# A change to a kernel

A Trainium2 kernel in raw Bass. Each change is traced through the code before it is run; then its result is given, and at the end why.

## The inputs

From the reference program:

~~~python
kernel_name = 'mk_prb_d1_jaxref_r8_b5fa3d'
~~~

The reference program's inputs, by name, type and shape:

~~~text
L0_attn_x: float32 [16, 256, 256]
L0_attn_gamma: float32 [256]
L0_attn_beta: float32 [256]
L0_attn_W1: float32 [128, 256]
L0_attn_b1: float32 [128]
L0_attn_W2: float32 [64, 128]
L0_attn_b2: float32 [64]
L0_attn_W3: float32 [1, 64]
L0_attn_b3: float32 [1]
L0_attn_Wqkv: float32 [192, 256]
L0_attn_bqkv: float32 [192]
L0_attn_Wout: float32 [256, 64]
L0_attn_bout: float32 [256]
L0_ffn_router: float32 [256, 8]
L0_ffn_w_up_gate: float32 [8, 256, 352]
L0_ffn_w_down: float32 [8, 176, 256]
L0_ffn_shared_w_up_gate: float32 [256, 1408]
L0_ffn_shared_w_down: float32 [704, 256]
~~~

## The kernel

This version passes the check below. Parts that the changes do not touch are left out, as marked.

~~~python
import concourse.bass as bass
from concourse import mybir
from contextlib import ExitStack
def lsn_attention_moe_block(
    nc: bass.Bass,
    x_d: bass.AP,
    gamma_d: bass.AP,
    beta_d: bass.AP,
    w1t_d: bass.AP,
    b1_d: bass.AP,
    w2t_d: bass.AP,
    b2_d: bass.AP,
# ... lines 13 to 20 left out
    wdn_d: bass.AP,
# ... lines 22 to 24 left out
):
# ... lines 26 to 31 left out
    ds = bass.ds
    P = 128
    NB, S, D = x_d.shape
    DC = D // P
    NT = NB * S // P
    HALVES = S // P
    F1, G2 = w2t_d.shape
    KD = woutt_d.shape[0]
    HEADS, HD = 32, KD // 32
    TOPK = max(1, int(S * 0.1))
    ROUNDS = (TOPK + 7) // 8
    EPS = 1e-5
    SCALE = float(HD) ** -0.5
    E = router_d.shape[1]
    TOKENS = NB * S
    CAP = -(-TOKENS * 2 * 5 // (E * 4))
    SLOTS = E * CAP
    I = wdn_d.shape[1]
    TAIL = 64
    IM = I - TAIL
    J = swdn_d.shape[0]
    JC = (J - TAIL) // P
# ... lines 54 to 56 left out
    STEPS = P // STEP_ROWS
    BSTEPS = HALVES * STEPS
# ... lines 59 to 64 left out
    CT = 4
    NCH = NT // CT
    BEHIND = 3
    XE = 4
    IDLE = 1200
    RING = 4
    AHEAD = 2
# ... lines 72 to 74 left out
    slot_dram = nc.dram_tensor("slot_inputs", (SLOTS, D), f32, kind="Internal").ap()
    xn_dram = nc.dram_tensor("xn_rows", (P, TOKENS // P, D), f32, kind="Internal").ap()
    yslot_dram = nc.dram_tensor("slot_outputs", (SLOTS, D), f32, kind="Internal").ap()
    ctx = ExitStack()
    with ctx:
        def sb(name, shape, dt=f32):
            return ctx.enter_context(nc.sbuf_tensor(name, shape, dt))
        def sem(name):
            return ctx.enter_context(nc.semaphore(name))
# ... lines 84 to 101 left out
        slot_put = sb("slot_put", [P, NT * 2], u32)
# ... lines 103 to 106 left out
        def halves(name, n, *dims):
            pair = []
            for half in ("high", "low"):
# ... lines 110 to 115 left out
        def part(n, *dims):
            at = taken[0]
            taken[0] = at + n
            assert taken[0] <= ARENA
            view = arena[:, at:at + n]
# ... lines 121 to 131 left out
        kvg = part(2 * TOPK * 2 * KD, 2, TOPK)
        prod_at = taken[0]
        prod = part(TOPK * KD).rearrange("p (h r d) -> p h r d", h=HEADS, r=TOPK)
        taken[0] = prod_at
        pv = part(TOPK * KD).rearrange("p (h r d) -> p h r d", h=HEADS, r=TOPK)
        pexp = part(TOPK * HEADS, HEADS)
        sums = arena[:, taken[0]:taken[0] + KD + HEADS]
        sc = part(TOPK * HEADS, HEADS)
# ... lines 140 to 158 left out
        zeros = part(SLOTS // P * D // NB)
        idle_cols = part(IDLE)
        assert taken[0] <= attn_base
        taken[0] = attn_base
        w1t = part(DC * F1, DC)
        wqkvt = part(DC * 3 * KD, DC)
        bqkv = part(3 * KD)
        xn1s = part(HALVES * D, HALVES)
        xn2s = part(HALVES * D, HALVES)
        xT1s = part(DC * S, DC)
        xn2T = part(DC * S, DC)
        stats = part(2 * HALVES * 6, 2, HALVES)
        mv = part(2 * HALVES * 2, 2, HALVES)
        veps = part(2 * HALVES, 2)
# ... lines 173 to 182 stand in the diff
        assert taken[0] <= prod_at + TOPK * (KD + 2 * HEADS)
        taken[0] = attn_base + TOPK * 2 * KD
        logits = part(NT * E, NT)
        best = part(NT * E, NT)
        besti = part(NT * E, NT).bitcast(u32)
        expert = part(NT * 2, NT)
        dlog = part(NT)
        edlog = part(NT)
        eden = part(NT)
        hot = [part(NT * E, NT) for _ in range(2)]
        hots = part(NT * E, NT)
# ... lines 194 to 201 left out
        assert taken[0] <= attn_base + 2 * TOPK * 2 * KD
        taken[0] = 0
        xe = [part(2 * D, 2) for _ in range(XE)]
        wug_r, wdn_r, wug, wdn = [], [], [], []
        for i in range(2):
            wug_r.append(halves(f"wug{i}", DC * 2 * I, DC, 2 * I))
            wug.append(under(DC * 2 * I, DC))
            wdn_r.append(halves(f"wdn{i}", 2 * D, 2, D))
            wdn.append(under(2 * D, 2))
        assert taken[0] <= 2 * TOKENS
        xTe_r = [halves(f"xTe{i}", DC * 256, DC, 256) for i in range(AHEAD + 1)]
        sge = [part(2 * 256, 2) for _ in range(2)]
        hTe_r = [halves(f"hTe{i}", 2 * 256, 2, 256) for i in range(BEHIND)]
# ... lines 215 to 234 left out
        sge.append(xstage[:, :, :])
        ps = ctx.enter_context(nc.psum_tensor("ps", [P, 8, 512], f32))
# ... lines 237 to 249 left out
        ps_exp = ps[:, 7, KD + HEADS:KD + HEADS + PART * TOPK].rearrange("p (h r) -> p h r", r=TOPK)
# ... lines 251 to 254 left out
        def ps_gate(g):
            return ps[0:IM, 2 * (g % 2), 0:256]
        def ps_up(g):
            return ps[0:IM, 2 * (g % 2) + 1, 0:256]
        def ps_tail(g):
            return ps[:, 2 * (g % 2), 256:512]
        def ps_down(g):
            return ps[:, 4 + g % 2, :].rearrange("p (n d) -> p n d", n=2)
# ... lines 263 to 266 left out
        ln_step = [sem(f"ln{r + 1}_step") for r in range(2)]
        rstd_ready = [sem(f"rstd{r + 1}_ready") for r in range(2)]
        logits_ready = sem("logits_ready")
        logits_saved = sem("logits_saved")
        t1_ready = sem("t1_ready")
        t2_ready = sem("t2_ready")
        xT1s_ready = sem("xT1s_ready")
        xn2T_ready = sem("xn2T_ready")
        h_ready = sem("h_ready")
        h_saved = sem("h_saved")
        qkv_ready = sem("qkv_ready")
# ... lines 278 to 283 stand in the diff
        route_step = sem("route_step")
        hot_ready = sem("hot_ready")
        dlog_ready = sem("dlog_ready")
        exp_routed = sem("exp_routed")
        counts_ready = sem("counts_ready")
        route_done = sem("route_done")
        scattered = sem("scattered")
        rested = sem("rested")
        r1_dve = sem("r1_dve")
        r1_act = sem("r1_act")
        l2_done = sem("l2_done")
# ... lines 295 to 306 left out
        wdn_loaded = [sem(f"wdn_loaded{i}") for i in range(2)]
        xn_spilled = sem("xn_spilled")
        we_high = [sem(f"we_high{i}") for i in range(2)]
        we_low = [sem(f"we_low{i}") for i in range(2)]
        xt_done = sem("xt_done")
        xt_high = sem("xt_high")
        xt_low = sem("xt_low")
        gu_done = sem("gu_done")
        silu_done = sem("silu_done")
        mul_done = sem("mul_done")
        h_high = sem("h_high")
        h_low = sem("h_low")
# ... lines 319 to 325 stand in the diff
        ssilu_done = sem("ssilu_done")
        smul_done = sem("smul_done")
        shigh_done = sem("shigh_done")
        slow_done = sem("slow_done")
        shared_high = sem("shared_high")
        shared_split = sem("shared_split")
        xT_high = sem("xT_high")
        xT_low = sem("xT_low")
        aoT_high = sem("aoT_high")
        aoT_low = sem("aoT_low")
        aoT_done = sem("aoT_done")
# ... lines 337 to 357 left out
        SM = JC + 1
        SLOTS_S = NCH * SM
        GROUPS = BSTEPS // 2
# ... lines 361 to 369 left out
        def wait_alone(eng, name, what, value):
            eng.wait_ge(what, value)
            eng.sem_inc(passed[name], 1)
        UG_HIGH = {GPE * e - 3: e for e in range(1, E)}
        UG_LOW = {GPE * e - 2: e for e in range(1, E)}
        DN_HIGH = {GPE * e: e for e in range(1, E)}
        DN_LOW = {GPE * e + 1: e for e in range(1, E)}
        ALL = GB * (E // 2)
        EXP_AT = (0, 4)
        SWUG_HIGH, SWUG_LOW = {29: 0, 31: 1}, {32: 0, 34: 1}
        SWDN_HIGH, SWDN_LOW = 34, 37
        EXP_GROUP = {5: NT - 4, 25: NT - 3}
        TOKENS_HIGH, TOKENS_LOW = 36, 38
        EXP_SLOT = {10: NT - 2, 33: NT - 1}
# ... lines 384 to 393 stand in the diff
            return ps[0:KD, 3, :]
        def ps_out(n, tiles=1):
            return ps[:, 4 + n:4 + n + tiles, 0:D]
        block = ctx.enter_context(nc.Block())
        @block.sync
        def _(sp):
            def load_x(b):
                sp.dma_start(xn1[:, ds(b * HALVES, HALVES), :], x_t[:, ds(b * HALVES, HALVES), :]).then_inc(x_loaded, 16)
            def load_const(dst, src, done):
                sp.dma_start(dst, src).then_inc(done, 16)
# ... lines 404 to 432 left out
            def store_batch(b):
                sp.dma_start(zv[:, ds(b, 1), :].rearrange("p k n -> p (k n)"), zeros).then_inc(slots_zeroed, 16)
                sp.wait_ge(ln_step[0], START + (b + 1) * LN[0])
                sp.dma_start(xn_dram[:, ds(b * HALVES, HALVES), :], xn1[:, ds(b * HALVES, HALVES), :]).then_inc(xn_spilled, 16)
                sp.wait_ge(qkv_saved, START + b * 2 + 2)
                sp.dma_start(kv_dram[ds(b * S, S), :].rearrange("(h p) n -> p h n", p=P), kvs)\
                  .then_inc(kv_stored, 16)
            with sp.Fori(0, NB - LOADS) as b:
                sp.wait_ge(x_loaded, b * 16 + 16 * LOADS)
                load_x(b + LOADS)
                store_batch(b)
            with sp.Fori(NB - LOADS, NB) as b:
                store_batch(b)
# ... lines 446 to 458 stand in the diff
            sp.wait_ge(r1_act, (NB - 1) * BSTEPS)
            def expert_rows(dram, g):
                return dram[ds(g // GPE * CAP, CAP), :].rearrange("(p n) d -> p n d", p=P)[:, 2 * (g % GPE):2 * (g % GPE) + 2, :]
            def load_gate_up(e):
                sp.dma_start(wug[e % 2], wug_d[ds(e, 1), :, :].rearrange("o (c p) m -> p (o c) m", p=P)).then_inc(wug_loaded[e % 2], 16)
            def load_down(e):
# ... lines 465 to 472 stand in the diff
                sp.wait_ge(down_copied, g + 1)
                sp.dma_start(expert_rows(yslot_dram, g), oute[g % 2]).then_inc(y_stored[g % 2], 16)
# ... lines 475 to 481 stand in the diff
            SWUG_LOAD = 5
            SWDN_LOAD = SWUG_LOAD + 2 * DC * SPLIT
            WIDTH = 2 * J // SPLIT
            def load_shared_gate_up(c, j):
                sp.dma_start(swug[:, c, j * WIDTH:(j + 1) * WIDTH], swug_d[c * P:(c + 1) * P, j * WIDTH:(j + 1) * WIDTH])\
                  .then_inc(swug_loaded, 16)
            def load_shared_down(m):
                if m < JC:
                    sp.dma_start(swdn[:, m, :], swdn_d[m * P:(m + 1) * P, :]).then_inc(swdn_loaded, 16)
                else:
                    sp.dma_start(swdn[0:KD, JC, :], woutt_d).then_inc(swdn_loaded, 16)
                    sp.dma_start(swdn[KD:KD + TAIL, JC, :], swdn_d[JC * P:J, :]).then_inc(swdn_loaded, 16)
            for g in range(ALL):
# ... lines 495 to 497 left out
                if g >= BEHIND:
                    store_group(g - BEHIND)
# ... lines 500 to 508 left out
                if g % GPE == BEHIND - 1 and 0 < g // GPE < E - 1:
                    sp.wait_ge(down_done, g - BEHIND + 1)
                    load_down(g // GPE + 1)
            def load_resid(c):
# ... lines 513 to 515 left out
                sp.dma_start(xnb, xn_dram[:, c * CT:(c + 1) * CT, :]).then_inc(resid_loaded, 16)
# ... lines 517 to 524 left out
            for g in range(ALL - BEHIND, ALL):
# ... lines 526 to 534 left out
        def _(pool):
# ... lines 536 to 556 left out
                nc.gpsimd.tensor_tensor(rstd[:, r, :], veps[:, r, :], neg_half, ALU.pow).then_inc(rstd_ready[r], 1)
            inverse_root(0, 0)
            with pool.Fori(0, NB - 1) as b:
                inverse_root(b + 1, 0)
                inverse_root(b, 1)
            inverse_root(NB - 1, 1)
            pool.wait_ge(kv_stored, START + 16 * NB)
            pool.wait_ge(slots_zeroed, 16 * NB)
            def pace(b, op):
                if op % EVERY == 0:
                    wait_alone(pool, "pool", l2_done, b * BSTEPS + (BSTEPS + GATHER_AT + op * BSTEPS // ROW))
# ... lines 568 to 583 stand in the diff
                    pace(b, TOPK + k)
                    put(xstage[:, 0, :], istage[:, k:k + 1])
            held = {}
            def hold(what, count):
                if count > held.get(what.name, 0):
                    held[what.name] = count
                    wait_alone(pool, "pool", what, count)
            def gather_turn(t, r):
                if t == NT - 4:
                    return l2_done, NB * BSTEPS - BSTEPS + GATHER_AT + r * (BSTEPS - GATHER_AT) // TOPK
                if t == NT - 1 and r >= IN_GROUPS:
                    return sgu_done, 1 + (r - IN_GROUPS) // 2
                return gu_done, GATHER_GROUP[t] + r * 5 // 8
            def gather_tile(b, h, first, paced, rows=range(TOPK)):
                t = b * HALVES + h
                wait_alone(pool, "pool", idx_ready, t + 1)
                if not first:
                    wait_alone(pool, "pool", attn_step, (t - 2) * AS + PV_DONE)
                for r in rows:
                    if r and r < paced:
                        pace(b, h * (ROW - TOPK) + r)
                    if r >= paced and t >= NT - 4:
                        hold(*gather_turn(t, r))
                    pool.indirect_dma_start(
                        out=kvg[:, h, r, :], out_offset=None, in_=kv_dram,
                        in_offset=bass.IndirectOffsetOnAxis(ap=gidx[:, h, r:r + 1], axis=0)).then_inc(gathered[h], 16)
            def split_expert(parts, loaded, count, done):
                pool.wait_ge(loaded, count)
                for i, (raw, high, low) in enumerate(parts):
                    nc.gpsimd.tensor_copy(high, raw).then_inc(we_high[0], 1)
# ... lines 614 to 624 stand in the diff
                    pool.wait_ge(down_done, ALL)
                if c >= 2:
                    pool.wait_ge(out_stored[c % 2], c // 2 * 32)
                if 2 <= c < NCH - 1:
                    hold(sgu_done, c * SM + 4)
                nc.gpsimd.tensor_tensor(fin[c % 2], resid, xnb, ALU.add).then_inc(resid_ready, 1)
                pool.wait_ge(resid_ready, 2 * c + 1)
                nc.gpsimd.tensor_tensor(fin[c % 2], fin[c % 2], bout[:, :].unsqueeze(1).to_broadcast([P, CT, D]), ALU.add)\
                    .then_inc(resid_ready, 1)
            GATHER_GROUP = {NT - 3: 0, NT - 2: 16, NT - 1: 32}
            IN_GROUPS = 13
            EVERY = 1
# ... lines 637 to 655 stand in the diff
            add_residual(0)
            gather_tile(NB - 1, 1, False, 0, range(IN_GROUPS + 4, TOPK))
            def output_turn(c, i):
                if c == 0:
                    return 4 + i * 3 // 4
                return (10, 15, 20, 25, 30, 36, 42)[c - 1] + i * 5 // 8
            def gather_outputs(c):
                if c == 0:
                    pool.wait_ge(down_done, ALL)
                    pool.wait_ge(y_stored[0], 16 * ALL // 2)
                    pool.wait_ge(y_stored[1], 16 * ALL // 2)
# ... lines 667 to 680 left out
        def _(pe):
            pe.wait_ge(made, MADE)
            def transpose_first(b):
                pe.wait_ge(ln_step[0], START + b * LN[0] + (LN[0] - 1))
                pe.wait_ge(xT1_kept, START + b)
                for h in range(HALVES):
                    for c in range(DC):
                        last = nc.tensor.transpose(ps_t1[:, c, h * P:(h + 1) * P], xn1s[:, h, c * P:(c + 1) * P], ident[:, :])
                last.then_inc(t1_ready, 1)
            def router_logits(b):
                pe.wait_ge(xT1s_ready, START + b + 1)
                pe.wait_ge(logits_saved, START + b)
                for h in range(HALVES):
                    for c in range(DC):
                        last = nc.tensor.matmul(ps_logit[:, h, :], xT1s[:, c, h * P:(h + 1) * P], router[:, c, :],
                                                start=(c == 0), stop=(c == DC - 1))
                last.then_inc(logits_ready, 1)
            def transpose_second(b):
                pe.wait_ge(ln_step[1], START + b * LN[1] + LN[1])
                pe.wait_ge(xn2T_ready, START + b * DC)
                for h in range(HALVES):
                    for c in range(DC):
                        last = nc.tensor.transpose(ps_t2[:, c, h * P:(h + 1) * P], xn2s[:, h, c * P:(c + 1) * P], ident[:, :])
                last.then_inc(t2_ready, 1)
            def project(b):
                pe.wait_ge(xn2T_ready, START + b * DC + DC)
                pe.wait_ge(h_saved, START + b * 2)
                for c in range(DC):
                    last = nc.tensor.matmul(ps_h, w1t[:, c, :], xn2T[:, c, :], start=(c == 0), stop=(c == DC - 1))
                last.then_inc(h_ready, 1)
                pe.wait_ge(qkv_saved, START + b * 2)
                for h in range(HALVES):
                    for c in range(DC):
                        last = nc.tensor.matmul(ps_qkv[:, h, 0:3 * KD], xn2T[:, c, h * P:(h + 1) * P], wqkvt[:, c, :],
                                                start=(c == 0), stop=(c == DC - 1))
                last.then_inc(qkv_ready, 1)
# ... lines 717 to 719 left out
            with pe.Fori(0, NB - 1) as b:
# ... lines 721 to 733 left out
            def layer2(n):
# ... lines 735 to 738 left out
                for u in range(2):
                    for v in range(2):
                        last = nc.tensor.matmul(ps_l2(n)[v * G2:(v + 1) * G2, u, :], w2t[:, :],
                                                r1[:, n % R1, 4 * u + 2 * v:4 * u + 2 * v + 2, :], start=True, stop=True)
                last.then_inc(l2_done, 1)
            def layer3(b, q):
                pe.wait_ge(r2_done, b * BSTEPS + 2 * q + 2)
                if q == 0 and b:
                    pe.wait_ge(sim_taken, b)
                at = 32 - 2 * q
                for c in range(4):
                    last = nc.tensor.matmul(ps[32 * c:32 * c + 32, 6, :], w3win[:, at:at + 32],
                                            r2[:, (2 * q + c // 2) % R2, 512 * (c % 2):512 * (c % 2) + 512],
                                            start=(q == 0), stop=(q == GROUPS - 1))
                if q == GROUPS - 1:
                    last.then_inc(l3_done, 1)
            for n in range(NB * BSTEPS):
                b, s = divmod(n, BSTEPS)
                if n == 1:
# ... lines 758 to 764 stand in the diff
                if s == L3_BEHIND + 1:
                    layer3(b, 0)
                elif s % 2 == 0 and s > L3_BEHIND:
                    layer3(b, (s - L3_BEHIND) // 2)
                elif s % 2 == 0 and s < L3_BEHIND and b:
                    layer3(b - 1, GROUPS + (s - L3_BEHIND) // 2)
            def products(to, weights, moving, first, last_one):
                for i, (a, b) in enumerate(((0, 0), (0, 1), (1, 0))):
                    mm = nc.tensor.matmul(to, weights[a], moving[b], start=(first and i == 0), stop=(last_one and i == 2))
                return mm
            def transpose_slots(g):
                if g == 0:
                    pe.wait_ge(attn_step, (NT - 5) * AS + (PV_DONE + 1))
                if g == 1:
                    pe.wait_ge(r2_done, NB * BSTEPS - 2)
# ... lines 780 to 784 left out
                for n in range(2):
                    for c in range(DC):
                        last = nc.tensor.transpose(ps_xt(g)[:, c, n * P:(n + 1) * P],
                                                   xe[g % XE][:, n, c * P:(c + 1) * P], ident[:, :])
                last.then_inc(xt_done, 1)
            def gate_up(g):
                i = g // GPE
                if g % GPE == 0:
                    pe.wait_ge(we_low[i % 2], i // 2 * 3 + 1)
                pe.wait_ge(xt_low, g + 1)
                if g >= 2:
                    pe.wait_ge(mul_done, g - 1)
                for to, col, w in ((ps_gate(g), 0, IM), (ps_up(g), IM, IM), (ps_tail(g), 2 * IM, 2 * TAIL)):
                    for c in range(DC):
                        last = products(to, [h[:, c, col:col + w] for h in wug_r[i % 2]], [h[:, c, :] for h in xTe_r[g % (AHEAD + 1)]],
                                        c == 0, c == DC - 1)
                last.then_inc(gu_done, 1)
# ... lines 802 to 817 stand in the diff
            for q in range(GROUPS - L3_BEHIND // 2, GROUPS):
                layer3(NB - 1, q)
            for g in range(ALL):
                if g + AHEAD < ALL:
                    transpose_slots(g + AHEAD)
                gate_up(g)
                if g >= BEHIND:
                    down(g - BEHIND)
            def transpose_heads(c):
                for n in range(CT):
                    last = nc.tensor.transpose(ps_heads()[:, n * P:(n + 1) * P], qao[:, c * CT + n, :], ident[:, :])
                last.then_inc(aoT_done, 1)
            def shared_gate_up(q):
# ... lines 831 to 843 left out
                for bank, at in ((2 * (q % 2), m * P), (2 * (q % 2) + 1, (JC + m) * P)) if m < JC else ((2, 2 * JC * P),):
                    for k in range(DC):
                        last = products(ps[:, bank, :], [w[:, k, at:at + P] for w in swug_r], [x[:, k, :] for x in xT_r[c % 2]],
                                        k == 0, k == DC - 1)
                last.then_inc(sgu_done, 1)
            def shared_down(q):
# ... lines 850 to 859 left out
                for n in range(CT):
                    last = products(ps_out(n)[:, 0, :], [h[:, n * P:(n + 1) * P] for h in hTs_r[q % RING]],
                                    [w[:, m, :] for w in swdn_r], m == 0, m == JC)
                    if m == JC and n % 2 == 1:
                        last.then_inc(sdown_done, 1)
            for q in range(SLOTS_S):
                shared_gate_up(q)
                if q < BEHIND:
                    down(ALL - BEHIND + q)
                if q >= BEHIND:
                    shared_down(q - BEHIND)
            for q in range(SLOTS_S - BEHIND, SLOTS_S):
# ... lines 872 to 875 left out
        def _(act):
            act.wait_ge(made, 5)
            nc.scalar.activation(smax[:, 0:1], ones[:, 0:1], ACT.Copy)
            def keep_first(b):
                act.wait_ge(ln_step[0], START + b * LN[0] + (LN[0] - 1))
                nc.scalar.activation(xn1[:, ds(b * HALVES, HALVES), :], xn1s, ACT.Copy).then_inc(ln_step[0], 1)
# ... lines 882 to 884 left out
                nc.scalar.activation(xT1[:, :, ds(b * S, S)], ps_t1, ACT.Copy).then_inc(xT1_kept, 1)
            def relu1(b, s):
                n = b * BSTEPS + s
                if n >= R1:
                    act.wait_ge(l2_done, n - R1 + 1)
# ... lines 890 to 893 left out
                for k in range(dve_rows(s), STEP_ROWS):
                    at = step_rows(s)[k]
                    last = nc.scalar.activation(r1[:, n % R1, k, :], h_rows(b, 0), ACT.Relu, bias=h_rows(b, 1)[:, at:at + 1])
                last.then_inc(r1_act, 1)
            def keep_second(b, ahead=0):
# ... lines 899 to 906 left out
                nc.scalar.activation(hneg[:, ds(b * S, S)], ps_h, ACT.Copy, scale=-1.0).then_inc(h_saved, 1)
                nc.scalar.activation(hb[:, ds(b * S, S)], ps_h, ACT.Identity, bias=b1[:, 0:1]).then_inc(h_saved, 1)
            keep_first(0)
            act.wait_ge(first_loaded, FIRST_CONSTS)
            with act.Fori(0, NB - 1) as b:
# ... lines 912 to 918 left out
            def relu2(n):
                act.wait_ge(l2_done, n + 1)
                if n == 0:
                    act.wait_ge(slots_zeroed, 16 * NB)
                    act.wait_ge(kv_stored, START + 16 * NB)
                    act.wait_ge(xn_spilled, 16 * NB)
                nc.scalar.activation(r2[:, n % R2, :].rearrange("p (u n) -> p u n", u=2), ps_l2(n), ACT.Relu, bias=b2[:, 0:1]).then_inc(r2_done, 1)
            def exp_scores(t, part):
                act.wait_ge(attn_step, t * AS + (SUBBED if part == 0 or t >= NT - 4 else SUBBED + 2))
                nc.scalar.activation(exps(t, part), sc[:, part * PART:(part + 1) * PART, :], ACT.Exp, scale=SCALE).then_inc(exp_ready, 1)
            for b in range(NB):
                for s in range(BSTEPS):
# ... lines 931 to 937 stand in the diff
                        relu2(n - LAG)
                    if s % STEPS in EXP_AT and b > 1:
                        exp_scores(b * HALVES + (s // STEPS - 4), EXP_AT.index(s % STEPS))
            for back in range(LAG, 0, -1):
                relu2(NB * BSTEPS - back)
            def gate_up_high(e):
                act.wait_ge(wug_loaded[e % 2], (e // 2 + 1) * 16)
# ... lines 945 to 951 stand in the diff
                act.wait_ge(swug_loaded, 128)
                nc.scalar.activation(swug_r[0][:, c, :], swug[:, c, :], ACT.Copy).then_inc(shared_high, 1)
            def shared_down_high():
                act.wait_ge(swdn_loaded, 16 * (JC + 2))
                nc.scalar.activation(swdn_r[0][:, :, :], swdn, ACT.Copy).then_inc(shared_high, 1)
            def tokens_high(c):
                if c >= 2:
                    act.wait_ge(sgu_done, (c - 1) * SM)
                if c == 1:
                    act.wait_ge(down_done, ALL)
                nc.scalar.activation(xT_r[c % 2][0][:, :, :], xT1[:, :, c * (CT * P):(c + 1) * (CT * P)], ACT.Copy).then_inc(xT_high, 1)
            def slots_high(g):
                act.wait_ge(xt_done, g + 1)
                if g == 0:
                    act.wait_ge(l2_done, NB * BSTEPS)
# ... lines 967 to 969 left out
            def copy_down(g):
# ... lines 971 to 973 left out
                nc.scalar.activation(oute[g % 2], ps_down(g), ACT.Copy).then_inc(down_copied, 1)
            def gate_silu(g):
# ... lines 976 to 978 left out
                nc.scalar.activation(sge[g % 3][0:IM, 0, :], ps_gate(g), ACT.Silu)
                nc.scalar.activation(sge[g % 3][TAIL:2 * TAIL, 1, :], ps_tail(g)[0:TAIL], ACT.Silu).then_inc(silu_done, 1)
            def activations_high(g):
                act.wait_ge(mul_done, g + 1)
                for rows, h, high, low in expert_activations(g):
                    last = nc.scalar.activation(high, h, ACT.Copy)
                last.then_inc(h_high, 1)
            for g in range(AHEAD):
                slots_high(g)
            for g in range(ALL):
# ... lines 989 to 993 left out
                if g >= BEHIND:
                    copy_down(g - BEHIND)
# ... lines 996 to 1008 left out
            def slot_silu(q):
                m = q % SM
                rows = slot_rows(m)
# ... lines 1012 to 1016 left out
                nc.scalar.activation(sgs[q % 2][rows], ps[:, 2 * (q % 2), :] if m < JC else ps[0:TAIL, 2, :], ACT.Silu).then_inc(ssilu_done, 1)
            def slot_high(q):
                rows = slot_rows(q % SM)
                act.wait_ge(smul_done, q + 1)
                nc.scalar.activation(hTs_r[q % RING][0][rows, :], sgs[q % 2][rows], ACT.Copy).then_inc(shigh_done, 1)
# ... lines 1022 to 1024 left out
            for q in range(SLOTS_S):
# ... lines 1026 to 1033 left out
                if q < BEHIND:
                    copy_down(ALL - BEHIND + q)
# ... lines 1036 to 1042 left out
        def _(dve):
            def tokens(b, h):
                return xn1[:, ds(b * HALVES + h, 1), :].rearrange("p o d -> p (o d)")
# ... lines 1046 to 1065 left out
            def save_logits(b):
                dve.wait_ge(logits_ready, START + b + 1)
                nc.vector.tensor_copy(logits[:, ds(b * HALVES, HALVES), :], ps_logit).then_inc(logits_saved, 1)
            def save_projections(b):
                dve.wait_ge(qkv_ready, START + b + 1)
                nc.vector.tensor_tensor(qao[:, ds(b * HALVES, HALVES), :], ps_qkv[:, :, 0:KD],
# ... lines 1072 to 1078 left out
            def relu1_begin(n):
                if n >= R1:
                    dve.wait_ge(l2_done, n - R1 + 1)
            def relu1_row(b, s, k):
                at = step_rows(s)[k]
                row = nc.vector.tensor_scalar(r1[:, (b * BSTEPS + s) % R1, k, :], h_rows(b, 0), h_rows(b, 1)[:, at:at + 1], 0.0, ALU.add, ALU.max)
# ... lines 1085 to 1102 left out
            with dve.Fori(1, NB - 1) as b:
                both_layernorms(b)
                save_projections(b - 1)
            statistics((NB - 1, 1))
            normalize(NB - 1, 1)
            save_logits(NB - 1)
            save_projections(NB - 2)
            rows_ahead()
            save_projections(NB - 1)
            steps = [0]
            def link(ins):
# ... lines 1114 to 1134 stand in the diff
                        link(nc.vector.tensor_tensor(hot[k], iota8[:, :].unsqueeze(1).to_broadcast([P, NT, E]),
                                                     expert[:, :, k:k + 1].to_broadcast([P, NT, E]), ALU.is_equal))
# ... lines 1137 to 1158 stand in the diff
                    link(nc.vector.scalar_tensor_tensor(slotf, expert, float(CAP), posc, ALU.mult, ALU.add))
                    link(nc.vector.tensor_copy(slot_get[:, :, :], slotf))
                    link(nc.vector.tensor_tensor(slot_put[:, :].rearrange("p (t k) -> p t k", k=2), slotf, over, ALU.add))
                    link(nc.vector.tensor_tensor(route_w[:, :, :], route_w[:, :, :], valid, ALU.mult))
                    dve.sem_inc(route_done, 1)
            dve.wait_ge(made, MADE)
            dve.wait_ge(late_loaded, LATE_CONSTS)
            dve.wait_ge(qkv_saved, START + 2 * NB)
            dve.wait_ge(logits_saved, START + NB)
            dve.wait_ge(h_saved, START + 2 * NB)
            dve.wait_ge(xT1_kept, START + NB)
# ... lines 1170 to 1185 left out
            def topk_rows(t, h, b):
                dve.wait_ge(topk_step, t * TS + TS)
                nc.vector.tensor_scalar(gidx[:, h, :], idx8[:, :, :].rearrange("p r k -> p (r k)"), batch_row[:, ds(b, 1)], None, ALU.add)\
# ... lines 1189 to 1195 left out
            def weigh(t, h, n, first=False):
# ... lines 1197 to 1200 left out
                dve.wait_ge(gathered[h], n * (16 * TOPK))
                nc.vector.tensor_tensor(prod.rearrange("p h r d -> p r h d"),
                                        kvg[:, h, :, 0:KD].rearrange("p r (h d) -> p r h d", d=2),
                                        query(t).unsqueeze(1).to_broadcast([P, TOPK, KD]).rearrange("p r (h d) -> p r h d", d=2), ALU.mult)\
# ... lines 1205 to 1211 left out
            def less_max(t):
                dve.wait_ge(attn_step, t * AS + 3)
                nc.vector.tensor_tensor(sc, sc, head_max(t).unsqueeze(2).to_broadcast([P, HEADS, TOPK]), ALU.subtract)\
                    .then_inc(attn_step, 1)
            def times_values(t, h, part):
                heads, cols = slice(part * PART, (part + 1) * PART), slice(KD + part * 2 * PART, KD + (part + 1) * 2 * PART)
                dve.wait_ge(exp_ready, 2 * t + part + 1)
                nc.vector.tensor_tensor(pv[:, heads, :, :].rearrange("p h r d -> p r h d"),
                                        kvg[:, h, :, cols].rearrange("p r (h d) -> p r h d", d=2),
                                        exps(t, part).rearrange("p h r -> p r h").unsqueeze(3).to_broadcast([P, TOPK, PART, 2]), ALU.mult)\
# ... lines 1222 to 1232 left out
            def scale(t):
                dve.wait_ge(attn_step, t * AS + (AS - 1))
                nc.vector.tensor_tensor(qao[:, ds(t, 1), :].rearrange("p o (h d) -> p (o h) d", d=2),
# ... lines 1236 to 1238 left out
            def pair_batch(b, done):
                if b == NB - 1:
                    dve.wait_ge(last_copied, 1)
                for s in range(0 if done else ROWS_AHEAD, BSTEPS):
# ... lines 1243 to 1250 left out
                    relu1_begin(b * BSTEPS + s)
# ... lines 1252 to 1296 left out
            def split_low(parts, high_done, done, low_done):
                for i, (raw, high, low) in enumerate(parts):
                    dve.wait_ge(high_done, done + (i + 1))
                    nc.vector.tensor_tensor(low, raw, high.bitcast(f32), ALU.subtract).then_inc(low_done, 1)
            def tokens_low(c):
                dve.wait_ge(xT_high, c + 1)
                high, low = xT_r[c % 2]
                nc.vector.tensor_tensor(low[:, :, :], xT1[:, :, c * (CT * P):(c + 1) * (CT * P)], high[:, :, :].bitcast(f32), ALU.subtract)\
# ... lines 1305 to 1309 left out
            def gate_times_up(g):
                dve.wait_ge(silu_done, g + 1)
                for (rows, h, high, low), up in zip(expert_activations(g), (ps_up(g), ps_tail(g)[TAIL:2 * TAIL])):
                    last = nc.vector.tensor_tensor(h, h, up, ALU.mult)
                last.then_inc(mul_done, 1)
            def activations_low(g):
                dve.wait_ge(h_high, g + 1)
                for rows, h, high, low in expert_activations(g):
                    last = nc.vector.tensor_tensor(low, h, high.bitcast(f32), ALU.subtract)
                last.then_inc(h_low, 1)
# ... lines 1320 to 1326 left out
            ATTENTION_AT = {g: (t, i) for t, groups in ((NT - 4, (0, 1, 2, 4, 9, 10, 12, 14)), (NT - 3, (19, 20, 22, 24, 27, 29, 35, 39)))
                            for i, g in enumerate(groups)}
            ATTENTION_SLOT = {q: (t, i) for t, slots in ((NT - 2, (0, 1, 6, 7, 12, 13, 18, 19)), (NT - 1, (24, 25, 30, 31, 36, 37, 42, 43)))
                              for i, q in enumerate(slots)}
# ... lines 1331 to 1358 left out
            for g in range(ALL):
# ... lines 1360 to 1367 left out
                if g in DN_LOW:
                    e = DN_LOW[g]
                    split_low(expert_down(e % 2), we_high[e % 2], e // 2 * 3 + 1, we_low[e % 2])
# ... lines 1371 to 1381 left out
            def slot_times_up(q):
                m = q % SM
                rows, bank = slot_rows(m), 2 * (q % 2) + 1 if m < JC else 2
                dve.wait_ge(ssilu_done, q + 1)
                nc.vector.tensor_tensor(sgs[q % 2][rows], sgs[q % 2][rows], ps[rows, bank, :], ALU.mult).then_inc(smul_done, 1)
            def slot_low(q):
                rows = slot_rows(q % SM)
                high, low = hTs_r[q % RING]
                dve.wait_ge(shigh_done, q + 1)
                nc.vector.tensor_tensor(low[rows, :], sgs[q % 2][rows], high[rows, :].bitcast(f32), ALU.subtract).then_inc(slow_done, 1)
            def heads_low(c):
                high, low = hTs_r[(c * SM + JC) % RING]
                dve.wait_ge(aoT_high, c + 1)
                nc.vector.tensor_tensor(low[0:KD, :], ps_heads(), high[0:KD, :].bitcast(f32), ALU.subtract).then_inc(aoT_low, 1)
# ... lines 1396 to 1445 left out
def kernel(**inputs):
# ... lines 1447 to 1452 left out
    for name, transposed in _INS:
# ... lines 1454 to 1456 left out
        elif name.endswith("up_gate"):
            g = a.reshape(a.shape[:-1] + (2, a.shape[-1] // 2))
            main, tail = g[..., :-64], g[..., -64:]
            a = _np.concatenate([p.reshape(a.shape[:-1] + (-1,)) for p in (main, tail)], axis=-1)
# ... lines 1461 to 1463 left out
    for i, (shape, dtype) in enumerate(_OUTS):
# ... lines 1465 to 1470 left out
~~~

## The check

Each version is built for the chip and then run in the instruction-level simulator with its race detector on. The run must end, and the outputs must be finite and agree with the reference within bounds. A version can fail by a data race, a semaphore race, a deadlock, NaN or inf, wrong values, a read of memory that it has not written, or a refusal by the build. The simulator fills memory that was never written with NaN and refuses most reads of bytes that still belong to an earlier tile.

## Change 1, to the kernel above

~~~diff
--- before.py
+++ after.py
@@ -173,10 +173,10 @@
         rstd = part(2 * HALVES, 2)
         neg_half = part(HALVES)
         assert taken[0] <= attn_base + TOPK * 2 * KD
-        FIRST_PUT = 9
+        FIRST_PUT, PUT_PLACES = 11, 9
         early_rows = []
         taken[0] = attn_base
-        for i in range(FIRST_PUT):
+        for i in range(PUT_PLACES):
             if i == TOPK * 2 * KD // (HALVES * D):
                 taken[0] = prod_at
             early_rows.append(part(HALVES * D, HALVES))
@@ -278,6 +278,7 @@
         qkv_saved = sem("qkv_saved")
         kv_stored = sem("kv_stored")
         staged = sem("staged")
+        put_again = [sem(f"put_again{i}") for i in range(FIRST_PUT - PUT_PLACES)]
         early_staged = [sem(f"early_staged{i}") for i in range(FIRST_PUT)]
         xT1_kept = sem("xT1_kept")
         slots_zeroed = sem("slots_zeroed")
@@ -319,7 +320,6 @@
         down_done = sem("down_done")
         down_copied = sem("down_copied")
         y_stored = [sem(f"y_stored{i}") for i in range(2)]
-        pads_zeroed = sem("pads_zeroed")
         swug_loaded = sem("swug_loaded")
         swdn_loaded = sem("swdn_loaded")
         sgu_done = sem("sgu_done")
@@ -384,10 +384,12 @@
         def expert_gate_up(i):
             return [(wug[i], *(h[:, :, :] for h in wug_r[i]))]
         def expert_down(i):
-            return [(wdn[i][rows, m, :], *(h[rows, m, :] for h in wdn_r[i])) for m, rows in enumerate((slice(0, IM), slice(TAIL, 2 * TAIL)))]
+            return [(wdn[i][rows, m, :], *(h[rows, m, :] for h in wdn_r[i])) for m, rows in enumerate((slice(0, IM), slice(0, P)))]
         def expert_activations(g):
-            return [(rows, sge[g % 3][rows, m, :], *(h[rows, m, :] for h in hTe_r[g % BEHIND]))
-                    for m, rows in enumerate((slice(0, IM), slice(TAIL, 2 * TAIL)))]
+            high, low = hTe_r[g % BEHIND]
+            tail = slice(TAIL, 2 * TAIL)
+            return [(slice(0, IM), sge[g % 3][0:IM, 0, :], high[0:IM, 0, :], low[0:IM, 0, :]),
+                    (tail, sge[g % 3][tail, 1, :], high[tail, 1, :], high[0:TAIL, 1, :])]
         def slot_rows(m):
             return slice(0, P) if m < JC else slice(KD, KD + TAIL)
         def ps_heads():
@@ -446,13 +448,15 @@
             sp.wait_ge(route_done, 1)
             sp.wait_ge(xn_spilled, 16 * NB)
             for i in range(FIRST_PUT):
-                sp.dma_start(early_rows[i], xn_dram[:, i * HALVES:(i + 1) * HALVES, :]).then_inc(early_staged[i], 16)
+                if i >= PUT_PLACES:
+                    sp.wait_ge(put_again[i - PUT_PLACES], 16 * 2 * HALVES)
+                sp.dma_start(early_rows[i % PUT_PLACES], xn_dram[:, i * HALVES:(i + 1) * HALVES, :]).then_inc(early_staged[i], 16)
             def stage(i):
                 sp.dma_start(xstage[:, 0, :], xn_dram[:, ds(i + FIRST_PUT * HALVES, 1), :].rearrange("p o d -> p (o d)")).then_inc(staged, 16)
                 sp.dma_start(istage[:, 0:2], slot_put[:, ds((i + FIRST_PUT * HALVES) * 2, 2)]).then_inc(staged, 16)
             stage(0)
             with sp.Fori(1, NT - FIRST_PUT * HALVES) as i:
-                sp.wait_ge(scattered, i * 32 + 16 * 2 * HALVES * FIRST_PUT)
+                sp.wait_ge(scattered, i * 32 + 16 * 2 * HALVES * PUT_PLACES)
                 stage(i)
             sp.wait_ge(last_copied, 1)
             sp.wait_ge(r1_dve, (NB - 1) * BSTEPS)
@@ -465,8 +469,9 @@
                 raw = wdn[e % 2]
                 sp.dma_start(raw[0:IM, 0, :], wdn_d[ds(e, 1), 0:IM, :].rearrange("o p d -> p (o d)"))\
                   .then_inc(wdn_loaded[e % 2], 16)
-                sp.dma_start(raw[TAIL:2 * TAIL, 1, :], wdn_d[ds(e, 1), IM:I, :].rearrange("o p d -> p (o d)"))\
-                  .then_inc(wdn_loaded[e % 2], 16)
+                for at in (0, TAIL):
+                    sp.dma_start(raw[at:at + TAIL, 1, :], wdn_d[ds(e, 1), IM:I, :].rearrange("o p d -> p (o d)"))\
+                      .then_inc(wdn_loaded[e % 2], 16)
             def load_slots(g):
                 sp.dma_start(xe[g % XE], expert_rows(slot_dram, g)).then_inc(xe_loaded[g % XE], 16)
             def store_group(g):
@@ -475,7 +480,7 @@
             for e in range(2):
                 load_gate_up(e)
                 load_down(e)
-            sp.wait_ge(scattered, 16 * 2 * NT)
+            sp.wait_ge(scattered, 16 * 2 * (NT - HALVES * (FIRST_PUT - PUT_PLACES)))
             for g in range(XE):
                 load_slots(g)
             SPLIT = 4
@@ -568,16 +573,17 @@
             def rest(count):
                 nc.gpsimd.memset(idle_cols, 0.0).then_inc(rested, 1)
                 wait_alone(pool, "pool", rested, count)
-            def put(rows, slots):
+            def put(rows, slots, landed=scattered):
                 pool.indirect_dma_start(out=slot_dram, out_offset=bass.IndirectOffsetOnAxis(ap=slots, axis=0), in_=rows, in_offset=None,
-                                        bounds_check=SLOTS - 1, oob_is_err=False).then_inc(scattered, 16)
+                                        bounds_check=SLOTS - 1, oob_is_err=False).then_inc(landed, 16)
             def scatter_early(i):
                 wait_alone(pool, "pool", early_staged[i], 16)
                 for h in range(HALVES):
                     for k in range(2):
                         n = (i * HALVES + h) * 2 + k
-                        put(early_rows[i][:, h, :], slot_put[:, n:n + 1])
-                    rest(i * HALVES + h + 1)
+                        put(early_rows[i % PUT_PLACES][:, h, :], slot_put[:, n:n + 1],
+                            put_again[i] if i < FIRST_PUT - PUT_PLACES else scattered)
+                rest(i + 1)
             def scatter_tile(b):
                 wait_alone(pool, "pool", staged, b * 32 + 32)
                 for k in range(2):
@@ -614,11 +620,6 @@
                     wait_alone(pool, "pool", we_high[0], done + (i + 1))
                     nc.gpsimd.tensor_tensor(low, raw, high.bitcast(f32), ALU.subtract).then_inc(we_low[0], 1)
                     wait_alone(pool, "pool", we_low[0], done + (i + 1))
-            def zero_pads():
-                pool.wait_ge(l2_done, NB * BSTEPS)
-                for high, low in (*wdn_r, *hTe_r):
-                    nc.gpsimd.memset(high[0:TAIL, 1, :].bitcast(f32), 0.0).then_inc(pads_zeroed, 1)
-                    nc.gpsimd.memset(low[0:TAIL, 1, :].bitcast(f32), 0.0).then_inc(pads_zeroed, 1)
             def add_residual(c):
                 pool.wait_ge(resid_loaded, (c + 1) * 32)
                 if c == 0:
@@ -637,19 +638,21 @@
             ROW = HALVES * TOPK + 2
             for i in range(FIRST_PUT):
                 scatter_early(i)
-            wait_alone(pool, "pool", scattered, 16 * 2 * HALVES * FIRST_PUT)
+            wait_alone(pool, "pool", scattered, 16 * 2 * HALVES * PUT_PLACES)
             gather_tile(0, 0, True, TOPK)
             scatter_tile(0)
             gather_tile(0, 1, True, TOPK)
-            with pool.Fori(1, NB - 2) as b:
+            with pool.Fori(1, NT - FIRST_PUT * HALVES) as b:
                 gather_tile(b, 0, False, TOPK)
                 scatter_tile(b)
+                gather_tile(b, 1, False, TOPK)
+            with pool.Fori(NT - FIRST_PUT * HALVES, NB - 2) as b:
+                gather_tile(b, 0, False, TOPK)
                 gather_tile(b, 1, False, TOPK)
             gather_tile(NB - 2, 0, False, 0)
             wait_alone(pool, "pool", gathered[0], (NB - 1) * (16 * TOPK))
             split_expert(expert_gate_up(0), wug_loaded[0], 16, 0)
-            split_expert(expert_down(0), wdn_loaded[0], 32, 1)
-            zero_pads()
+            split_expert(expert_down(0), wdn_loaded[0], 48, 1)
             gather_tile(NB - 2, 1, False, 0)
             gather_tile(NB - 1, 0, False, 0)
             gather_tile(NB - 1, 1, False, 0, range(IN_GROUPS + 4))
@@ -758,7 +761,7 @@
                     pe.wait_ge(h_saved, START + 2 * NB)
                     pe.wait_ge(qkv_saved, START + 2 * NB)
                 layer2(n)
-                if n == 10:
+                if n == 6:
                     count_choices()
                 if n == STEPS:
                     pe.wait_ge(route_done, 1)
@@ -802,16 +805,16 @@
             def down(g):
                 pe.wait_ge(h_low, g + 1)
                 i = g // GPE
-                if g == 0:
-                    pe.wait_ge(pads_zeroed, 4 + 2 * BEHIND)
                 if g % GPE == 0:
                     pe.wait_ge(we_low[i % 2], i // 2 * 3 + 3)
                 if g >= 2:
                     pe.wait_ge(down_copied, g - 1)
+                high, low = hTe_r[g % BEHIND]
                 for n in range(2):
-                    for m, rows in enumerate((slice(0, IM), slice(0, P))):
-                        last = products(ps_down(g)[:, n, :], [h[rows, m, n * P:(n + 1) * P] for h in hTe_r[g % BEHIND]],
-                                        [h[rows, m, :] for h in wdn_r[i % 2]], m == 0, m == 1)
+                    products(ps_down(g)[:, n, :], [h[0:IM, 0, n * P:(n + 1) * P] for h in (high, low)],
+                             [w[0:IM, 0, :] for w in wdn_r[i % 2]], True, False)
+                    for k, w in enumerate(wdn_r[i % 2]):
+                        last = nc.tensor.matmul(ps_down(g)[:, n, :], high[:, 1, n * P:(n + 1) * P], w[:, 1, :], start=False, stop=k == 1)
                 last.then_inc(down_done, 1)
             for g in range(AHEAD):
                 transpose_slots(g)
@@ -931,7 +934,7 @@
                     n = b * BSTEPS + s
                     if n >= ROWS_AHEAD:
                         relu1(b, s)
-                    if n == 9:
+                    if n == 5:
                         act.wait_ge(dlog_ready, 1)
                         nc.scalar.activation(edlog, dlog, ACT.Exp).then_inc(exp_routed, 1)
                     if n >= LAG:
@@ -945,7 +948,7 @@
                 for raw, high, low in expert_gate_up(e % 2):
                     nc.scalar.activation(high, raw, ACT.Copy).then_inc(we_high[e % 2], 1)
             def down_high(e):
-                act.wait_ge(wdn_loaded[e % 2], (e // 2 + 1) * 32)
+                act.wait_ge(wdn_loaded[e % 2], (e // 2 + 1) * 48)
                 for raw, high, low in expert_down(e % 2):
                     nc.scalar.activation(high, raw, ACT.Copy).then_inc(we_high[e % 2], 1)
             def shared_gate_up_high(c):
@@ -1114,21 +1117,21 @@
                 steps[0] += 1
                 ins.then_inc(route_step, 1)
                 dve.wait_ge(route_step, steps[0])
-            ROUTED = NT // 4
+            ROUTED = NT // 2
             def route(s):
-                if 2 <= s < 6:
+                if 2 <= s < 4:
                     for t in range((s - 2) * ROUTED, (s - 1) * ROUTED):
                         nc.vector.max(best[:, t, :], logits[:, t, :]).then_inc(route_step, 1)
                         steps[0] += 1
-                if s == 6:
+                if s == 4:
                     dve.wait_ge(route_step, steps[0])
                     link(nc.vector.tensor_tensor(dlog.rearrange("p (t o) -> p t o", o=1), best[:, :, 1:2], best[:, :, 0:1], ALU.subtract))
                     dve.sem_inc(dlog_ready, 1)
-                if 6 <= s < 10:
-                    for t in range((s - 6) * ROUTED, (s - 5) * ROUTED):
+                if 4 <= s < 6:
+                    for t in range((s - 4) * ROUTED, (s - 3) * ROUTED):
                         nc.vector.max_index(besti[:, t, :], best[:, t, :], logits[:, t, :]).then_inc(route_step, 1)
                         steps[0] += 1
-                if s == 10:
+                if s == 6:
                     dve.wait_ge(route_step, steps[0])
                     link(nc.vector.tensor_copy(expert, besti[:, :, 0:2]))
                     for k in range(2):
@@ -1137,22 +1140,22 @@
                     nc.vector.tensor_tensor(hots, hot[0], hot[1], ALU.add).then_inc(hot_ready, 1)
                 w0 = route_w[:, :, 0:1].rearrange("p t o -> p (t o)")
                 w1 = route_w[:, :, 1:2].rearrange("p t o -> p (t o)")
-                if s == 11:
+                if s == 7:
                     dve.wait_ge(exp_routed, 1)
                     link(nc.vector.tensor_scalar(eden, edlog, 1.0, None, ALU.add))
                     link(nc.vector.reciprocal(w0, eden))
                     link(nc.vector.tensor_tensor(w1, w0, edlog, ALU.mult))
-                if s == 13:
+                if s == 8:
                     dve.wait_ge(counts_ready, 1)
                     for e in range(E):
                         link(nc.vector.tensor_tensor_scan(filled[:, :, e], ones[:, 0:NT], ps_count[:, :, e], 0.0, ALU.mult, ALU.add))
-                if s == 14:
+                if s == 9:
                     link(nc.vector.tensor_tensor(base, filled, ps_count, ALU.subtract))
                     link(nc.vector.tensor_tensor(base, base, ps_before, ALU.add))
                     for k in range(2):
                         link(nc.vector.tensor_tensor(hotpos[k], hot[k], base, ALU.mult))
                         link(nc.vector.tensor_reduce(pos[:, :, k], hotpos[k], AX, ALU.add))
-                if s == 15:
+                if s == 10:
                     link(nc.vector.tensor_scalar(posc, pos, float(CAP - 1), None, ALU.min))
                     link(nc.vector.tensor_scalar(valid, pos, float(CAP), None, ALU.is_lt))
                     link(nc.vector.tensor_scalar(over, pos, float(CAP), float(2 * SLOTS), ALU.is_ge, ALU.mult))
~~~

### Trace

1. Hunks in order.
 - Arena: `FIRST_PUT, PUT_PLACES = 11, 9`. Nine places `early_rows[0..8]` are kept.
 - Semaphores: two `put_again` are added, `early_staged` grows to 11, and `pads_zeroed` is removed.
 - `expert_down` covers rows 0:128 for m=1. `expert_activations` sends the tail's low half to `high[0:TAIL, 1, :]`.
 - sync: the early loads reuse places 0 and 1, and the thresholds on `scattered` change. `load_down` makes three DMAs. The final `scattered` count is smaller.
 - pool: `put` takes `landed`, `rest` runs once per i, `zero_pads` is removed, the batch loop is split in two, and the down wait is 48.
 - tensor: `count_choices` moves from n=10 to n=6, and `down` gets new products without the pad wait.
 - scalar: Exp of `dlog` moves from n=9 to n=5, and the down wait is a multiple of 48.
 - vector: routing steps 2..15 are compressed to 2..10 with `ROUTED = NT // 2`.

2. Sizes. The old staged loop made `NT - 18` stages, and the old pool made `NB - 2` calls of `scatter_tile`. With HALVES=2 and NT=2·NB this gives NB=16, NT=32. `ps_down` puts n=2 by d in 512 columns, so D=256. S=256 gives TOPK=25.

3. Do the puts cover every tile? The early puts cover tiles 0..21. Late ones: `scatter_tile(0)`, then `Fori(1, 10)`, ten calls for tiles 22..31. sync stages i=0..9, also ten. The gathers run b=1..9 in the first loop and b=10..13 in the second, then 14 and 15 as before.

4. Counts on `scattered`. i=0,1 go to `put_again[i]`, each 2·2·16=64, equal to the wait `16 * 2 * HALVES`. i=2..10 give 9·64=576, equal to the pool's `16 * 2 * HALVES * PUT_PLACES`. Stage i waits for 576+32i: i=1 needs 608 (tile 0's two puts), i=9 needs 864. The total is 576+320=896, and the last wait is 32·(32−4)=896. Each threshold is the sum of all increments that can have been issued by then, since a later `scatter_tile` needs a later `stage`. No partial completions of a later put can stand in for an earlier one.

5. Reuse of places 0 and 1. sync waits for `put_again[0]` at 64 and then loads `early_rows[0]` for i=9. The pool reads it after `early_staged[9]` reaches 16. Is there a cycle? The pool's i=0 and i=1 puts need only `early_staged[0]` and `[1]`, issued before sync blocks, so no cycle. Does anything order the first two groups' slot writes before `load_slots`? sync has itself waited on both `put_again`. Are they ordered before gathers overwrite the places? The pool's wait on `early_staged[9]` and `[10]` follows sync's waits, and the reused places' own puts are in the 576. The largest `slot_put` column is (10·2+1)·2+1=43, below 64.

6. `rest(i + 1)` waits 1..11 with one increment each, which matches. Four indirect puts now run between rests; `gather_tile` issues up to 25 without one. The Trainium skill warns of too many descriptors for the Pool carveout ("Debugging Trainium Hangs"), but the longer runs of the gathers are already in use here.

7. Late gathers. The removed `zero_pads` carried `pool.wait_ge(l2_done, NB * BSTEPS)`. The next work is `gather_tile(14, 1)`, t=29, into `kvg[:, 1]`. Its own waits `idx_ready` and `attn_step, (t - 2) * AS + PV_DONE` order the index and the overwritten rows. `gather_turn` gives gu_done ≥ 0 for r=0, which adds no wait, and none is needed for data.

8. Routing order on vector. s=2 and s=3 take max of tiles 0..15 and 16..31. s=4 waits `route_step` for all 32, computes `dlog`, then starts `max_index`; s=5 finishes tiles 16..31. s=6 waits before reading `besti`. s=7 uses `edlog`, s=8 `ps_count`, s=9 `base` and `pos`, s=10 the slots and `route_done`. Every producer stays before its consumer, and each `link` waits for its own increment.

9. Can the three engines deadlock? scalar at n=5 waits for `dlog_ready` from s=4. Vector at s=4 needs only `l2_done` of 5−R1, work that scalar already fed with relu1 through step 5. Vector at s=7 waits for Exp, which scalar reaches with nothing newer than s=4. Tensor after `layer2(6)` waits for `hot_ready` from s=6, where vector needs at most l2_done 7−R1. Vector at s=8 waits for counts, which need rows of step 6, issued by then. Tensor's wait for `route_done` at n=16 is reached later than s=10 can be. The lines that call `route` and define R1 and LAG are left out; the relation of n to s is no tighter in direction than before (a margin of 2 instead of 3 for the counts).

10. Does an earlier `route_done` let early loads hit live data? Vector waited for `qkv_saved`, `h_saved` and `xT1_kept` before the steps, so the projection buffers at `attn_base` are dead. Routing buffers start at `attn_base + TOPK * 2 * KD`, past six rows of 512 when KD=64 (3072 of 3200), and the other three rows go to `prod_at`.

11. Down weights. `raw[0:64, 1]` and `raw[64:128, 1]` both get rows IM:I; with m=0 this is three DMAs, 48. The pool waits for 48 and scalar for 48 and multiples. `we_high` and `we_low` still get 3 per expert. Refill: `load_down(2)` at g=7 waits for down_done 5, so down(4) has ended, beyond all splits of expert 0. The wider rows are covered by the same chain.

12. Down arithmetic. `high[:, 1]` holds low activations in rows 0:64 and high ones in 64:128; w[:, 1] holds the tail weights twice. k=0 gives (h_lo+h_hi)·w_hi, k=1 gives (h_lo+h_hi)·w_lo. That is the three needed products plus the small low-low one. Columns 0:IM keep three products. `start` is true only at the first matmul per n. The second n clears bits of its bank after n=0's group is closed, and nothing is added there again.

13. Are all 128 rows written before the read? Scalar writes `high[64:128, 1]` before `h_high`, vector writes `high[0:64, 1]` before `h_low`, and `down` waits for `h_low`. `low[:, 1]` is no longer read, so the memsets lose their purpose. `wdn_r[i][:, 1]` is written in full by the copies and subtractions.

14. Is the new vector operand legal? `tensor_tensor(low, h, high)` has both inputs starting at partition 64 and the output at 0. The hazard in "VectorE: DVE Perf Modes" concerns two SBUF inputs that start in different quadrants, and here they agree. An output in another quadrant than the inputs is no part of that hazard. Input rows 64:128 and output rows 0:64 do not overlap.

15. Reuse of `hTe_r[g % 3]`: vector's write into `high` at g follows `h_high` g+1. Scalar's own write needs down(g−3) ended, which `copy_down(g - BEHIND)` waits for; where it stands against `activations_high` is left out, but the old scalar write to `high` needed the same ordering.

16. No fault is found in the printed lines. The riskiest new access is the reload of `early_rows[0]` and `[1]`, closed by `sp.wait_ge(put_again[i - PUT_PLACES], 16 * 2 * HALVES)`. Next comes the cross-partition low half, closed by `pe.wait_ge(h_low, g + 1)`. The remaining risk lies in left-out waits that name `FIRST_PUT` or depend on routing pace. The forecast is a pass.

Verdict before the run: it passes the check (chance of passing: 84 in 100).

### Result

The version passed the check.

## Why change 1 passed

A near version failed with a semaphore race:

~~~text
SemaphoreRace: SP (I-244) waits for semaphore $139 scattered >= 64, which can be met by Pool (I-602) (incremented it to 16), Pool (I-605) (incremented it to 32), Pool (I-608) (incremented it to 48), Pool (I-611) (incremented it to 64) and also by Pool (I-619) (incremented it to 80), Pool (I-622) (incremented it to 96), Pool (I-625) (incremented it to 112), Pool (I-628) (incremented it to 128): on hardware the wait may pass after either.
~~~

From that version to this one:

~~~diff
--- before.py
+++ after.py
@@ -279,4 +279,5 @@
         kv_stored = sem("kv_stored")
         staged = sem("staged")
+        put_again = [sem(f"put_again{i}") for i in range(FIRST_PUT - PUT_PLACES)]
         early_staged = [sem(f"early_staged{i}") for i in range(FIRST_PUT)]
         xT1_kept = sem("xT1_kept")
@@ -449,5 +450,5 @@
             for i in range(FIRST_PUT):
                 if i >= PUT_PLACES:
-                    sp.wait_ge(scattered, 16 * 2 * HALVES * (i - PUT_PLACES + 1))
+                    sp.wait_ge(put_again[i - PUT_PLACES], 16 * 2 * HALVES)
                 sp.dma_start(early_rows[i % PUT_PLACES], xn_dram[:, i * HALVES:(i + 1) * HALVES, :]).then_inc(early_staged[i], 16)
             def stage(i):
@@ -456,5 +457,5 @@
             stage(0)
             with sp.Fori(1, NT - FIRST_PUT * HALVES) as i:
-                sp.wait_ge(scattered, i * 32 + 16 * 2 * HALVES * FIRST_PUT)
+                sp.wait_ge(scattered, i * 32 + 16 * 2 * HALVES * PUT_PLACES)
                 stage(i)
             sp.wait_ge(last_copied, 1)
@@ -480,5 +481,5 @@
                 load_gate_up(e)
                 load_down(e)
-            sp.wait_ge(scattered, 16 * 2 * NT)
+            sp.wait_ge(scattered, 16 * 2 * (NT - HALVES * (FIRST_PUT - PUT_PLACES)))
             for g in range(XE):
                 load_slots(g)
@@ -573,7 +574,7 @@
                 nc.gpsimd.memset(idle_cols, 0.0).then_inc(rested, 1)
                 wait_alone(pool, "pool", rested, count)
-            def put(rows, slots):
+            def put(rows, slots, landed=scattered):
                 pool.indirect_dma_start(out=slot_dram, out_offset=bass.IndirectOffsetOnAxis(ap=slots, axis=0), in_=rows, in_offset=None,
-                                        bounds_check=SLOTS - 1, oob_is_err=False).then_inc(scattered, 16)
+                                        bounds_check=SLOTS - 1, oob_is_err=False).then_inc(landed, 16)
             def scatter_early(i):
                 wait_alone(pool, "pool", early_staged[i], 16)
@@ -581,5 +582,6 @@
                     for k in range(2):
                         n = (i * HALVES + h) * 2 + k
-                        put(early_rows[i % PUT_PLACES][:, h, :], slot_put[:, n:n + 1])
+                        put(early_rows[i % PUT_PLACES][:, h, :], slot_put[:, n:n + 1],
+                            put_again[i] if i < FIRST_PUT - PUT_PLACES else scattered)
                 rest(i + 1)
             def scatter_tile(b):
@@ -637,5 +639,5 @@
             for i in range(FIRST_PUT):
                 scatter_early(i)
-            wait_alone(pool, "pool", scattered, 16 * 2 * HALVES * FIRST_PUT)
+            wait_alone(pool, "pool", scattered, 16 * 2 * HALVES * PUT_PLACES)
             gather_tile(0, 0, True, TOPK)
             scatter_tile(0)
~~~

The easiest place to break is the reload of two early places. sync refills `early_rows[0]` and `early_rows[1]` for i = 9 and 10 while the Pool queue may already be issuing later puts. `sp.wait_ge(put_again[i - PUT_PLACES], 16 * 2 * HALVES)` keeps it right: `put_again[0]` and `put_again[1]` each receive four puts of 16, exactly 64, and nothing else.

The near version waited on `scattered` with `16 * 2 * HALVES * (i - PUT_PLACES + 1)`, which is 64 for i = 9. Its message lists four increments to 64 (I-602 to I-611) and four more to 128 (I-619 to I-628), likely the puts of i = 0 and i = 1. Nothing holds the second four until the wait has passed or until the first four have landed; `rest` waits only for a memset.

The message gives the rule: no wait that different increments can meet. "DMA: Bandwidth & Descriptors" gives the chip reason: engines finish independently, so a later DMA's early increments can fill the count of an earlier one. The place could then be overwritten while a put still reads it (not run on a chip).

The counts moved too. The nine remaining groups give 576, each `scatter_tile` adds 32 and the total is 896. A later `scatter_tile` waits for its `staged`, so no later put can meet a stage's wait.

The trace in hindsight. The forecast was right. Step 5 decided it, with the counts of step 4: each `put_again` gets exactly its own four puts, and the pool passes `early_staged[9]` only after sync's wait. Recounted: 4·16 = 64, 9·64 = 576, 576 + 9·32 = 864, 576 + 10·32 = 896 and 32·28 = 896; all agree. Ten late tiles are one call plus nine from `Fori(1, 10)`. The trace did not say outright why one shared semaphore would race there; the near run shows it. Step 9 rested on left-out calls of `route` with R1 and LAG, and step 15 on the left-out wait in `copy_down`; step 6 leaned on existing gathers. The pass settles these doubts for the simulator only.

To carry over. When a staging place is reloaded behind a semaphore wait while later DMAs may already be issued, check that the wait is on a semaphore that only that place's earlier DMAs increment, or takes the sum of all increments that can have been issued by then, or that later increments are held until the wait passes or until the increments it counts have landed. Then recount every other threshold on the semaphore those DMAs left.
